# A change to a kernel

A Trainium2 kernel in Tile. Each change is traced through the code before it is run; then its result is given, and at the end why.

## The inputs

From the reference program:

~~~python
kernel_name = 'mk_seq_postln_d1_jaxref_r4_43dfb8'
~~~

The reference program's inputs, by name, type and shape:

~~~text
L0_attn_x: float32 [8, 1024, 256]
L0_attn_Wq: float32 [256, 1024]
L0_attn_bq: float32 [1024]
L0_attn_Wk: float32 [256, 1024]
L0_attn_bk: float32 [1024]
L0_attn_Wv: float32 [256, 1024]
L0_attn_bv: float32 [1024]
L0_attn_Wo: float32 [1024, 256]
L0_attn_bo: float32 [256]
L0_ffn_in_proj_w: float32 [768, 256]
L0_ffn_in_proj_b: float32 [768]
L0_ffn_out_proj_w: float32 [256, 256]
L0_ffn_out_proj_b: float32 [256]
L0_ffn_ln1_g: float32 [256]
L0_ffn_ln1_b: float32 [256]
L0_ffn_ln2_g: float32 [256]
L0_ffn_ln2_b: float32 [256]
L0_ffn_wg: float32 [256, 8]
L0_ffn_w1: float32 [8, 256, 1024]
L0_ffn_b1: float32 [8, 1024]
L0_ffn_w2: float32 [8, 1024, 256]
L0_ffn_b2: float32 [8, 256]
~~~

## The kernel

This version passes the check below. Parts that the changes do not touch are left out, as marked.

~~~python
from contextlib import ExitStack
import concourse.bass as bass
import concourse.tile as tile
from concourse import mybir
from concourse.masks import make_identity, make_upper_triangular
from concourse._compat import with_exitstack
FP = mybir.dt.float32
BF = mybir.dt.bfloat16
I32 = mybir.dt.int32
ET = mybir.EngineType
AF = mybir.ActivationFunctionType
ALU = mybir.AluOpType
AX = mybir.AxisListType
PSUM = bass.MemoryType.PSUM
P = 128
D = 256
DC = D // P
H1, C1 = 16, 64
HID = H1 * C1
L, N = 8, 1024
NT = L * N // P
NJ = N // P
E, FF = 8, 1024
FC = FF // P
CAP = L * N // E
RW = 2 * D + 1
EARLY = 2
EPS = 1e-5
MASKED = 1e30
@with_exitstack
def fused_kernel(ctx: ExitStack, tc: tile.TileContext, a: dict, out: bass.AP):
    nc = tc.nc
    const = ctx.enter_context(tc.tile_pool(name="const", bufs=1))
    small = ctx.enter_context(tc.tile_pool(name="small", bufs=4))
    ident = const.tile([P, P], FP, name="ident")
    make_identity(nc, ident)
    mhalf = const.tile([P, 1], FP, name="mhalf")
    nc.gpsimd.memset(mhalf, -0.5)
    dram = ctx.enter_context(tc.tile_pool(name="dram", bufs=1, space=bass.MemoryType.DRAM))
    x1_d = dram.tile([L * N, D], FP, name="x1_d")
    rows_d = dram.tile([L * N, RW], FP, name="rows_d")
    def norm_scalars(r):
        st = small.tile([P, 6], FP, name="st")
        nc.vector.bn_stats(out=st, in_=r)
        mv = small.tile([P, 2], FP, name="mv")
        nc.vector.bn_aggr(out=mv, in_=st)
        ve = small.tile([P, 1], FP, name="ve")
        nc.gpsimd.tensor_scalar(ve, mv[:, 1:2], EPS, None, ALU.add)
        rs = small.tile([P, 1], FP, name="rs")
        nc.gpsimd.tensor_tensor(rs, ve, mhalf, ALU.pow)
        return mv[:, 0:1], rs
    phase_a(tc, a, ident, x1_d, norm_scalars)
    late = ctx.enter_context(tc.tile_pool(name="late", bufs=1))
    keep = {
        "w12": late.tile([P, DC, E, D], FP, name="w12"),
        "acc": late.tile([P, E, D], FP, name="acc"),
        "hot": late.tile([P, E, NT], FP, name="hot"),
        "gain": late.tile([P, D], FP, name="gain"),
        "red": late.tile([P, NT], FP, name="red"),
    }
    constants(nc, late, keep)
    nc.scalar.dma_start(keep["gain"], a["ln2_g"].partition_broadcast(P))
    phase_b(tc, a, ident, x1_d, rows_d, keep, norm_scalars)
    phase_c(tc, a, ident, rows_d, keep, out)
def constants(nc, late, keep):
    def new(name, shape):
        keep[name] = late.tile(shape, FP, name=name)
        return keep[name]
    def count(name, shape, pattern, base, step):
        nc.gpsimd.iota(
            new(name, shape), pattern=pattern, base=base, channel_multiplier=step, allow_small_or_imprecise_dtypes=True
        )
    nc.gpsimd.memset(new("ones", [P, P]), 1.0)
    make_upper_triangular(nc, new("before", [P, P]), val=1.0, diag=False)
    rank = new("rank", [P, E])
# ... lines 76 to 81 left out
    count("place", [P, NT], [[P, NT]], 0, 1)
    count("column", [P, P], [[1, P]], 0, 0)
    nc.gpsimd.memset(new("quarter", [P, 1]), 0.25 * EPS)
def phase_a(tc, a, ident, x1_d, norm_scalars):
    nc = tc.nc
    G = 4
    NR = 4
    with (
        tc.tile_pool(name="aw", bufs=1) as wp,
        tc.tile_pool(name="ax", bufs=2) as xp,
        tc.tile_pool(name="ae", bufs=8) as ep,
        tc.tile_pool(name="aone", bufs=1) as op,
        tc.tile_pool(name="apair", bufs=3, space=PSUM) as pq,
        tc.tile_pool(name="aps", bufs=1, space=PSUM) as pps,
        tc.manual_schedule(),
    ):
# ... lines 98 to 100 left out
        def load(t):
            xT = xp.tile([P, DC, P], FP, name="xT")
            nc.sync.dma_start(xT, xT_d[:, :, t * P : (t + 1) * P])
            xT_of[t] = xT
        load(0)
        w, bias = {}, {}
        for n in ("k", "q", "v"):
            w[n] = wp.tile([P, DC, HID], FP, name=f"w{n}")
            nc.sync.dma_start(w[n], a[f"W{n}"].rearrange("(c p) f -> p c f", p=P))
        for n in ("k", "q"):
            bias[n] = wp.tile([P, HID], FP, name=f"b{n}")
            nc.scalar.dma_start(bias[n], a[f"b{n}"].partition_broadcast(P))
        nc.vector.tensor_scalar(bias["q"], bias["q"], C1**-0.5, None, ALU.mult)
        bv = wp.tile([P, HID // P], FP, name="bv")
        nc.scalar.dma_start(bv, a["bv"].rearrange("(c p) -> p c", p=P), allow_slow_non_contiguous=True)
        wo = wp.tile([P, HID // P, D], FP, name="wo")
        nc.sync.dma_start(wo, a["Wo"].rearrange("(c p) d -> p c d", p=P))
        bo = wp.tile([P, D], FP, name="bo")
        nc.scalar.dma_start(bo, a["bo"].partition_broadcast(P))
        sel = wp.tile([P, 4, 32], BF, name="sel")
        late = wp.tile([P, 32], BF, name="late")
        tri = ep.tile([P, 2, 512], FP, name="e")[:, 0, 0:P]
        nc.gpsimd.memset(tri, -MASKED)
        nc.gpsimd.affine_select(
            out=tri, in_=tri, pattern=[[-1, P]], compare_op=ALU.is_gt, fill=0.0, base=0, channel_multiplier=1
        )
        for u in range(4):
# ... lines 128 to 130 left out
        HH = HID // 2
        lim = {}
        for n, big in (("hi", 3e38), ("lo", -3e38)):
            lim[n] = wp.tile([P, HH], FP, name=f"lim_{n}")
            nc.vector.memset(lim[n], big)
            nc.vector.memset(lim[n].rearrange("p (h c) -> p h c", c=C1)[:, :, 0:1], -big)
        odd = wp.tile([P, 1], FP, name="odd")
        nc.vector.tensor_reduce(odd, ident.rearrange("p (t s) -> p s t", s=2)[:, 1, :], AX.X, ALU.add)
        minus = wp.tile([P, 4], FP, name="minus")
# ... lines 140 to 144 left out
        for i in range(2):
            Ls.append(wp.tile([P, 16, 4, 32], FP, name=f"L{i}"))
            R = wp.tile([P, 4, 8, C1], FP, name=f"R{i}")
            nc.gpsimd.memset(R, 0.0)
            Rs.append(R)
            V = wp.tile([P, 2, H1, 4, 32], FP, name=f"V{i}")
# ... lines 151 to 154 left out
        def preset(i):
            nc.vector.tensor_copy(Ls[i], minus[:, None, :, None].to_broadcast([P, 16, 4, 32]))
        preset(0)
        event = wp.tile([1, 1], FP, name="event")
        wait = mybir.DependencyInfo(mybir.DependencyClass.Sync, mybir.DependencyReason.DATA)
        nd = wp.tile([P, 2, HID], FP, name="nd")
        state = {}
        def proj_k(t, half):
            if half == 0:
                state["k", t] = xp.tile([P, HID], FP, name="k")
            k = state["k", t]
            cols = slice(half * 512, half * 512 + 512)
            ps = pps.tile([P, 512], FP, name="ps")
            for c in range(DC):
                nc.tensor.matmul(ps, xT_of[t][:, c, :], w["k"][:, c, cols], start=c == 0, stop=c == DC - 1)
            nc.vector.tensor_tensor(k[:, cols], ps, bias["k"][:, cols], ALU.add)
        def proj_v(t, half):
            if half == 0:
                state["vT", t] = op.tile([P, HID // P, P], FP, name="vT")
            vT = state["vT", t]
            ps = pps.tile([P, 512], FP, name="ps")
# ... lines 176 to 191 left out
        def spread_v(t, ww, part):
            src = state["vT", t].rearrange("p i (w u a b) -> p i w u a b", w=2, u=4, a=4)
            V = Vs[ww].rearrange("p j (i r) u (a b) -> p j i r u a b", r=2, a=4)
            for qd in (2 * part, 2 * part + 1):
                for aa in range(4):
                    nc.vector.tensor_copy(
                        V[32 * aa : 32 * aa + 32, qd % 2, :, qd // 2, :, aa, 0:4],
                        src[32 * qd : 32 * qd + 32, :, ww, :, aa, :],
                    )
        def proj_q(t, half):
            if half == 0:
                state["qm", t] = xp.tile([P, 2, HID], FP, name="qm")
            qm = state["qm", t]
            cols = slice(half * 512, half * 512 + 512)
            ps = pps.tile([P, 512], FP, name="ps")
            for c in range(DC):
                nc.tensor.matmul(ps, xT_of[t][:, c, :], w["q"][:, c, cols], start=c == 0, stop=c == DC - 1)
            nc.vector.scalar_tensor_tensor(
                qm[:, 0, cols], ps, C1**-0.5, bias["q"][:, cols], ALU.mult, ALU.add
            )
        def extrema(t, half):
            k = state["k", t]
            cols = slice(half * HH, half * HH + HH)
            hi = op.tile([P, HH], FP, name="hi")
            nc.vector.tensor_tensor_scan(hi, lim["hi"], k[:, cols], 0.0, ALU.min, ALU.max)
            lo = op.tile([P, HH], FP, name="lo")
            nc.vector.tensor_tensor_scan(lo, lim["lo"], k[:, cols], 0.0, ALU.max, ALU.min)
            state["hilo", t, half] = hi, lo
        def maxima(t, half):
            qm = state["qm", t]
            hi, lo = state["hilo", t, half]
            cols = slice(half * HH, half * HH + HH)
            nc.vector.tensor_tensor(hi, hi, qm[:, 0, cols], ALU.mult)
            nc.vector.tensor_tensor(lo, lo, qm[:, 0, cols], ALU.mult)
            nc.vector.tensor_tensor(qm[:, 1, cols], hi, lo, ALU.max)
        def build(t, r):
# ... lines 228 to 230 left out
            R = Rs[r % 2].rearrange("(x b s) c h i -> x b s c (h i)", b=4, s=2)
# ... lines 232 to 246 left out
        def gather(r):
            one = nc.gpsimd.memset(event, 0.0)
            for _, dma in state["moved"]:
                tc.add_manual_dep(one.ins, dma.ins.name, wait, reason="operands")
            state["ready", r % 2] = one, state["moved"]
        def scores(t, c, which):
# ... lines 253 to 255 left out
            pair = [pq.tile([P, 2, 512], FP, name="pair") for _ in range(2)]
# ... lines 257 to 271 left out
            for x, h in enumerate(heads):
                for u in range(4):
# ... lines 274 to 283 left out
                    tc.add_manual_dep(one.ins, ready.ins.name, wait, reason="operands")
# ... lines 285 to 288 left out
            for i in range(2):
                e = ep.tile([P, 2, 512], FP, name="e")
# ... lines 291 to 293 left out
        def sums(t, c, which):
            ww = c // 4
            h0 = (c % 4) * G
            ps = pps.tile([P, 512], FP, name="sum")
# ... lines 298 to 319 left out
            if which == 0:
                state["S", t, c] = xp.tile([P, 4, G, C1], FP, name="S")
            S = state["S", t, c]
# ... lines 323 to 334 left out
        def divide(t, part):
            if part == 0:
                state["att", t] = op.tile([P, HID], FP, name="att")
            att = state["att", t]
            cols = slice(part * 256, part * 256 + 256)
            nc.vector.reciprocal(att[:, cols], nd[:, 1, cols])
            nc.vector.tensor_tensor(att[:, cols], att[:, cols], nd[:, 0, cols], ALU.mult)
        def store(t):
            nc.sync.dma_start(x1_d[t * P : (t + 1) * P, :], state["x1o", t])
        def turn(t, half):
            if half == 0:
                state["attT", t] = op.tile([P, HID // P, P], FP, name="attT")
            att, attT = state["att", t], state["attT", t]
            ps = pps.tile([P, 512], FP, name="ps")
            for i in range(4):
                c = 4 * half + i
                nc.tensor.transpose(ps[:, i * P : (i + 1) * P], att[:, c * P : (c + 1) * P], ident)
            nc.scalar.copy(attT[:, 4 * half : 4 * half + 4, :], ps)
        def residual(t):
            xr = xp.tile([P, D], FP, name="xr")
            nc.sync.dma_start(xr, x_d[:, t, :])
            state["xr", t] = xr
        def residual_bias(t):
            xr = state["xr", t]
            nc.vector.tensor_tensor(xr, xr, bo, ALU.add)
        def output(t, half):
            attT = state["attT", t]
            if half == 0:
                state["po", t] = pps.tile([P, 512], FP, name="ps")
            ps = state["po", t]
            for c in range(4 * half, 4 * half + 4):
                nc.tensor.matmul(
                    ps[:, :D], attT[:, c, :], wo[:, c, :], start=c == 0, stop=c == HID // P - 1
                )
            if half == 1:
                r = op.tile([P, D], FP, name="r")
                nc.vector.tensor_tensor(r, ps[:, :D], state["xr", t], ALU.add)
                state["r", t] = r, norm_scalars(r)
        def normal(t):
            r, (mean, rs) = state["r", t]
            o = xp.tile([P, D], FP, name="x1o")
            nc.vector.tensor_scalar(o, r, mean, rs, ALU.subtract, ALU.mult)
            state["x1o", t] = o
# ... lines 378 to 381 left out
        after = {4: ("-", turn, 0), 5: ("-", turn, 1)}
# ... lines 383 to 399 left out
        def side(t, job):
            if job is None:
                return
            which, fn, *args = job
            tt = t + {"+": 1, "": 0, "-": -1, "--": -2}[which]
            if 0 <= tt < NT:
                fn(tt, *args)
# ... lines 407 to 421 left out
        before = None
        for t in range(NT + 1):
            live, more = t < NT, t + 1 < NT
            for c in range(8):
                if live:
                    scores(t, c, 2)
                if c % 2 == 1 and (live and c < 7 or more):
                    gather((c + 1) // 2 % 4)
                if before is not None:
                    sums(*before, 1)
                    before = None
                if c == 0 and more:
                    load(t + 1)
                if live and c % 2 == 0 and c < 6:
                    build(t, c // 2 + 1)
                elif c == 6 and more:
                    build(t + 1, 0)
                if c == 4 and t > 1:
                    store(t - 2)
                for job in fill_a.get(c, ()):
# ... lines 442 to 445 left out
                if live:
                    scores(t, c, 1)
                    sums(t, c, 0)
                    before = (t, c)
                for job in fill_b.get(c, ()):
                    side(t, job)
                side(t, after.get(c))
        normal(NT - 1)
        store(NT - 1)
def phase_b(tc, a, ident, x1_d, rows_d, keep, norm_scalars):
    nc = tc.nc
    HW = 64
    B = P // L
    NB = P // B
    with (
        tc.tile_pool(name="bw", bufs=1) as wp,
        tc.tile_pool(name="bgroup", bufs=2) as gp,
        tc.tile_pool(name="bx", bufs=3) as xp,
        tc.tile_pool(name="bwork", bufs=2) as kp,
        tc.tile_pool(name="bsc", bufs=2, space=PSUM) as p2,
        tc.tile_pool(name="bps", bufs=1, space=PSUM) as p1,
        tc.tile_pool(name="bfill", bufs=3, space=PSUM) as pf,
        tc.manual_schedule(),
    ):
        wi = wp.tile([P, DC, 3 * D], FP, name="wi")
        nc.scalar.dma_start(wi, a["in_wT"].rearrange("(c p) f -> p c f", p=P))
        bqk = wp.tile([P, 4], FP, name="bqk")
# ... lines 473 to 475 left out
        for n in ("in_b_v", "out_b", "ln1_g", "ln1_b", "ln2_b"):
            rows[n] = wp.tile([P, D], FP, name=f"row_{n}")
            nc.scalar.dma_start(rows[n], a[n].partition_broadcast(P))
        wout = wp.tile([P, DC, D], FP, name="wout")
        nc.sync.dma_start(wout, a["out_wT"].rearrange("(c p) f -> p c f", p=P))
        wg = wp.tile([P, DC, E], FP, name="wg")
        nc.sync.dma_start(wg, a["wg"].rearrange("(c p) e -> p c e", p=P))
        b1 = wp.tile([P, FC, E], FP, name="b1")
        nc.sync.dma_start(b1, a["b1T"].rearrange("(c p) e -> p c e", p=P))
        w12, acc = keep["w12"], keep["acc"]
        nc.gpsimd.memset(acc, 0.0)
        nc.sync.dma_start(acc[0:1].rearrange("p e d -> p (e d)"), a["b2"].rearrange("(o e) d -> o (e d)", o=1))
        rep = wp.tile([P, L, B], BF, name="rep")
        other = wp.tile([P, L, B], BF, name="other")
        nc.vector.memset(rep, 0.0)
        nc.vector.memset(other, 0.0)
        for h in range(2):
            r = slice(h * HW, h * HW + B)
            nc.vector.tensor_copy(rep[r], ident[r, None, r].to_broadcast([B, L, B]))
            nc.vector.tensor_scalar(other[r], rep[r], -1.0, MASKED, ALU.add, ALU.mult)
        G = {}
        x1_v = x1_d.rearrange("(l j p) d -> j p l d", p=P, j=NJ)
        rows_v = rows_d.rearrange("(l j p) d -> j p l d", p=P, j=NJ)
        hot_v = keep["hot"].rearrange("p e (l j) -> p j l e", j=NJ)
        red_v = keep["red"].rearrange("p (l j) -> p j l", j=NJ)
        def load_x(j):
            G["x", j] = xp.tile([P, L, D], FP, name="x")
            nc.sync.dma_start(G["x", j], x1_v[j])
        def turn_x(j, l0):
            if l0 == 0:
                G["xT", j] = wp.tile([P, DC, NB, L, B], FP, name="xT")
                G["qk", j] = gp.tile([P, DC, 2, N], FP, name="qk")
            ps = pf.tile([P, 512], FP, name="fill")
            for l in range(2):
                for c in range(DC):
                    n = 2 * l + c
                    nc.tensor.transpose(
                        ps[:, n * P : (n + 1) * P], G["x", j][:, l0 + l, c * P : (c + 1) * P], ident
                    )
            for l in range(2):
                nc.vector.tensor_copy(
                    G["xT", j][:, :, :, l0 + l, :],
                    ps[:, l * D : (l + 1) * D].rearrange("p (c b n) -> p c b n", c=DC, n=B),
                )
        def project_qk(j, c, which, half):
            xT = G["xT", j].rearrange("p c b l n -> p c (b l n)")
            cols = slice(half * 512, half * 512 + 512)
            ch = which * DC + c
            ps = pf.tile([P, 512], FP, name="fill")
            for d in range(DC):
                nc.tensor.matmul(
                    ps, wi[:, d, ch * P : (ch + 1) * P], xT[:, d, cols], start=d == 0, stop=d == DC - 1
                )
            nc.scalar.activation(
                G["qk", j][:, c, which, cols],
                ps,
                AF.Identity,
# ... lines 533 to 535 left out
        def project_v(j, b0):
            xT = G["xT", j].rearrange("p c b l n -> p c b (l n)")
            if b0 == 0:
                G["v", j] = gp.tile([P, NB, D], FP, name="v")
            ps = pf.tile([P, 512], FP, name="fill")
            for b in range(2):
                for d in range(DC):
                    nc.tensor.matmul(
                        ps[:, b * D : (b + 1) * D],
                        xT[:, d, b0 + b, :],
# ... lines 546 to 549 left out
            nc.vector.tensor_tensor(
                G["v", j][:, b0 : b0 + 2, :],
                ps.rearrange("p (b d) -> p b d", b=2),
                rows["in_b_v"][:, None, :].to_broadcast([P, 2, D]),
                ALU.add,
            )
        def scores(j, c, ib):
            qk = G["qk", j]
            sc = p2.tile([P, 2, 512], FP, name="sc")
            prs = [slice(h * HW, (h + 1) * HW) for h in range(2)]
            for h in range(2):
                nc.tensor.matmul(
                    sc[:, h, :].rearrange("p (b k) -> p b k", b=4),
                    rep[prs[h]].rearrange("p l n -> p (l n)"),
                    other[prs[h]].rearrange("p l n -> p (l n)")[:, None, :].to_broadcast([HW, 4, P]),
                    start=True,
                    stop=False,
                    skip_group_check=True,
                )
            for b in range(4):
                cols = slice((4 * ib + b) * P, (4 * ib + b + 1) * P)
                for h in range(2):
                    nc.tensor.matmul(
                        sc[:, h, b * P : (b + 1) * P],
                        qk[prs[h], c, 0, cols],
                        qk[prs[h], c, 1, cols],
                        start=False,
                        stop=b == 3,
                        skip_group_check=True,
                    )
            mx = kp.tile([P, 8], FP, name="mx")
            nc.vector.tensor_reduce(mx, sc.rearrange("p h (b k) -> p (h b) k", b=4), AX.X, ALU.max)
            nc.vector.tensor_scalar(mx, mx, -1.0, None, ALU.mult)
            s = kp.tile([P, 8, P], FP, name="s")
            sm = kp.tile([P, 8], FP, name="sm")
            return sc, mx, s, sm
        def weights(state, half):
            sc, mx, s, sm = state
            for g in range(4 * half, 4 * half + 4):
                nc.scalar.activation(
                    s[:, g, :],
                    sc[:, g // 4, (g % 4) * P : (g % 4 + 1) * P],
                    AF.Exp,
                    bias=mx[:, g : g + 1],
                    accum_out=sm[:, g : g + 1],
                )
        def normed(state):
            sc, mx, s, sm = state
            nc.vector.reciprocal(sm, sm)
            nc.vector.tensor_tensor(s, s, sm[:, :, None].to_broadcast([P, 8, P]), ALU.mult)
        def turn_s(state):
            pt, s = state[0], state[2]
            for g in range(8):
                nc.tensor.transpose(pt[:, g // 4, (g % 4) * P : (g % 4 + 1) * P], s[:, g, :], ident)
            sT = kp.tile([P, 8, P], FP, name="sT")
            nc.scalar.copy(sT, pt)
            return sT
        def weighted(j, c, ib, sT):
            if c == 0 and ib == 0:
                G["oT", j] = gp.tile([P, DC, L, P], FP, name="oT")
            ps = pf.tile([P, 512], FP, name="fill")
            for b in range(4):
                for h in range(2):
                    ch = (2 * c + h) * HW
                    nc.tensor.matmul(
                        ps[h * HW : (h + 1) * HW, b * P : (b + 1) * P],
                        G["v", j][:, 4 * ib + b, ch : ch + HW],
                        sT[:, 4 * h + b, :],
                        start=True,
                        stop=True,
                        skip_group_check=True,
                    )
            nc.scalar.copy(
                G["oT", j][:, c, :, 64 * ib : 64 * ib + 64].rearrange("p l (b n) -> p b l n", n=B),
                ps.rearrange("p (b l n) -> p b l n", b=4, n=B),
            )
        def residual(j, l0):
            xb = kp.tile([P, 2, D], FP, name="xb")
            nc.gpsimd.tensor_tensor(
                xb, G["x", j][:, l0 : l0 + 2, :], rows["out_b"][:, None, :].to_broadcast([P, 2, D]), ALU.add
            )
            return xb
        def output(j, l0):
            xb = residual(j, l0)
            ps = pf.tile([P, 512], FP, name="fill")
            for l in range(2):
                for c in range(DC):
                    nc.tensor.matmul(
                        ps[:, l * D : (l + 1) * D],
                        G["oT", j][:, c, l0 + l, :],
                        wout[:, c, :],
                        start=c == 0,
                        stop=c == DC - 1,
                    )
            r = kp.tile([P, 2, D], FP, name="r")
            nc.vector.tensor_tensor(r, ps.rearrange("p (l d) -> p l d", l=2), xb, ALU.add)
            G["r", j, l0] = r, [norm_scalars(r[:, l, :]) for l in range(2)]
        def normal(j, l0):
            r, sc = G["r", j, l0]
            yx = kp.tile([P, 2, 2 * D], FP, name="yx")
            y = yx[:, :, :D]
            G["y", j, l0] = y
            for l in range(2):
                nc.vector.tensor_scalar(y[:, l, :], r[:, l, :], sc[l][0], sc[l][1], ALU.subtract, ALU.mult)
            both = [P, 2, D]
            for n, op in (("ln1_g", ALU.mult), ("ln1_b", ALU.add)):
                nc.gpsimd.tensor_tensor(y, y, rows[n][:, None, :].to_broadcast(both), op)
            nc.gpsimd.tensor_tensor(
                yx[:, :, D:], G["x", j][:, l0 : l0 + 2, :], rows["ln2_b"][:, None, :].to_broadcast(both), ALU.add
            )
            nc.sync.dma_start(rows_v[j][:, l0 : l0 + 2, : 2 * D], yx)
        def turn_y(j, l0):
            y = G["y", j, l0]
            ps = pf.tile([P, 512], FP, name="fill")
            for l in range(2):
                for c in range(DC):
                    n = 2 * l + c
                    nc.tensor.transpose(
                        ps[:, n * P : (n + 1) * P], y[:, l, c * P : (c + 1) * P], ident
                    )
            yT = kp.tile([P, 4, P], FP, name="yT")
            nc.scalar.copy(yT, ps)
            G["yT", j, l0] = yT
        def logits(j, l0):
            yT = G["yT", j, l0]
            ps = pf.tile([P, 512], FP, name="fill")
            for l in range(2):
                for c in range(DC):
                    nc.tensor.matmul(
                        ps[:, l * E : (l + 1) * E],
                        yT[:, 2 * l + c, :],
                        wg[:, c, :],
                        start=c == 0,
                        stop=c == DC - 1,
                    )
            if l0 == 0:
                G["lg", j] = kp.tile([P, L, E], FP, name="lg")
            nc.vector.tensor_copy(
                G["lg", j][:, l0 : l0 + 2, :], ps[:, : 2 * E].rearrange("p (l e) -> p l e", l=2)
            )
        def over_experts(v):
            return v[:, :, None].to_broadcast([P, L, E])
        def exps(j):
            lg = G["lg", j]
            top = kp.tile([P, L], FP, name="top")
            nc.vector.tensor_reduce(top, lg, AX.X, ALU.max)
            nc.vector.tensor_tensor(lg, lg, over_experts(top), ALU.subtract)
            nc.scalar.activation(lg, lg, AF.Exp)
        def choice(j):
            lg = G["lg", j]
            total = kp.tile([P, L], FP, name="total")
            nc.vector.tensor_reduce(total, lg, AX.X, ALU.add)
            nc.vector.reciprocal(total, total)
            nc.vector.tensor_tensor(lg, lg, over_experts(total), ALU.mult)
            gate = kp.tile([P, L, 1], FP, name="gate")
            nc.vector.tensor_reduce(gate[:, :, 0], lg, AX.X, ALU.max)
            nc.sync.dma_start(rows_v[j][:, :, 2 * D :], gate, allow_slow_non_contiguous=True)
            rank = keep["rank"][:, None, :].to_broadcast([P, L, E])
            nc.vector.tensor_tensor(lg, lg, over_experts(gate[:, :, 0]), ALU.is_equal)
            nc.vector.tensor_tensor(lg, lg, rank, ALU.mult)
            nc.vector.tensor_reduce(red_v[:, j], lg, AX.X, ALU.max)
            nc.vector.tensor_tensor(hot_v[:, j], rank, over_experts(red_v[:, j]), ALU.is_equal)
        def load_expert(e, piece, w1=True):
            f0 = piece * 2 * P
            G["we", e, piece] = []
            for n in ("w1", "w2") if w1 else ("w2",):
                w = kp.tile([P, 2, D], FP, name=n)
                src = a["w1T" if n == "w1" else n][e, f0 : f0 + 2 * P, :]
                nc.sync.dma_start(w, src.rearrange("(c p) d -> p c d", p=P))
                G["we", e, piece].append(w)
        def expert(e, piece):
            w1, w2 = G["we", e, piece]
            if piece == 0:
                G["pw", e] = p1.tile([P, 512], FP, name="pw")
            pw = G["pw", e]
            for i in range(2):
                fc = piece * 2 + i
                for d in range(DC):
                    nc.tensor.matmul(
                        pw[:, d * D : (d + 1) * D],
                        w1[:, i, d * P : (d + 1) * P],
                        w2[:, i, :],
                        start=fc == 0 and d == 0,
                        stop=fc == FC - 1,
                        skip_group_check=True,
                    )
            expert_bias(e, piece)
            if piece == 3:
                nc.scalar.copy(w12[:, :, e, :], pw.rearrange("p (c d) -> p c d", c=DC))
            following = 4 * e + piece + 2
            if following < 4 * EARLY:
                load_expert(*divmod(following, 4))
        def expert_bias(e, piece):
            for i in range(2):
                fc = piece * 2 + i
                nc.vector.scalar_tensor_tensor(
                    acc[:, e, :], G["we", e, piece][-1][:, i, :], b1[:, fc, e : e + 1], acc[:, e, :], ALU.mult, ALU.add
                )
        def fills(j):
            o = [[], [], [], []]
            nxt, prv = j + 1, j - 1
            N = nxt < NJ
            O = prv >= 0
            X = 0 <= j < E - EARLY
            def put(part, ok, fn, *args):
                if ok:
                    o[part].append((fn, *args))
            put(0, N, turn_x, nxt, 0)
            put(0, N, turn_x, nxt, 2)
            put(0, N, turn_x, nxt, 4)
            put(0, O, output, prv, 0)
            put(0, N, turn_x, nxt, 6)
            put(0, O, output, prv, 2)
            put(0, X, expert_bias, EARLY + j, 0)
            put(0, O, normal, prv, 0)
            put(0, N, project_qk, nxt, 0, 0, 0)
            put(1, O, normal, prv, 2)
            put(1, O, turn_y, prv, 0)
            put(1, O, output, prv, 4)
            put(1, N, project_qk, nxt, 0, 0, 1)
            put(1, O, logits, prv, 0)
            put(1, O, normal, prv, 4)
            put(1, O, turn_y, prv, 2)
            put(1, X, expert_bias, EARLY + j, 1)
            put(1, N, project_v, nxt, 0)
            put(1, O, logits, prv, 2)
            put(1, N, project_qk, nxt, 0, 1, 0)
            put(2, O, turn_y, prv, 4)
            put(2, O, output, prv, 6)
            put(2, N, project_qk, nxt, 0, 1, 1)
            put(2, O, logits, prv, 4)
            put(2, O, normal, prv, 6)
            put(2, X, expert_bias, EARLY + j, 2)
            put(2, N, project_v, nxt, 2)
            put(2, N, project_qk, nxt, 1, 0, 0)
            put(2, N, project_v, nxt, 4)
            put(3, O, turn_y, prv, 6)
            put(3, N, project_qk, nxt, 1, 0, 1)
            put(3, N, project_v, nxt, 6)
            put(3, O, logits, prv, 6)
            put(3, O, exps, prv)
            put(3, X, expert_bias, EARLY + j, 3)
            put(3, N, project_qk, nxt, 1, 1, 0)
            put(3, O, choice, prv)
            put(3, N, project_qk, nxt, 1, 1, 1)
            if j == NJ - 1:
                for n in range(4):
                    for i in range(EARLY):
                        k = EARLY * n + i
                        put(n, True, expert, *divmod(k, 4))
            return o
        before = None
        for j in range(-1, NJ + 1):
            if j < 0:
                load_x(0)
                load_x(1)
            parts = fills(j)
            for n in range(4):
                work = list(parts[n])
                def some(k):
                    for _ in range(k):
                        if work and not (n == 0 and before and work[0][0] is output):
                            fn, *args = work.pop(0)
                            fn(*args)
                live = 0 <= j < NJ
                if live:
                    if j < E - EARLY:
                        load_expert(EARLY + j, n, False)
                    if j == NJ - 2 and n > 1:
                        load_expert(0, n - 2)
                    c, ib = divmod(n, 2)
# ... lines 821 to 833 left out
                if live:
                    before = j, c, ib, st
                if n == 2 and 0 <= j and j + 2 < NJ:
                    load_x(j + 2)
def phase_c(tc, a, ident, rows_d, keep, out):
    nc = tc.nc
    ST = CAP // P
    Q = 4
    NQ = NT // Q
    with (
        tc.tile_pool(name="cone", bufs=1) as op,
        tc.tile_pool(name="cwork", bufs=4) as kp,
        tc.tile_pool(name="crow", bufs=5) as gp,
        tc.tile_pool(name="cnorm", bufs=3) as np_,
        tc.tile_pool(name="cexp", bufs=3) as xp,
        tc.tile_pool(name="cp", bufs=3, space=PSUM) as pp,
        tc.tile_pool(name="cw", bufs=1, space=PSUM) as pw,
        tc.tile_pool(name="cq", bufs=4, space=PSUM) as pq,
        tc.manual_schedule(),
    ):
        hot, red, first, place = keep["hot"], keep["red"], keep["first"], keep["place"]
        flat = hot.rearrange("p e t -> p (e t)")
        def new(name, shape=(P, NT)):
            return op.tile(list(shape), FP, name=name)
        def tt(o, x, y, alu):
            nc.vector.tensor_tensor(o, x, y, alu)
        ex = {}
        def load(e):
            if e < E:
                ex[e] = [xp.tile([P, FC, D], FP, name=n) for n in ("w1", "w2")]
                for tile_, n in zip(ex[e], ("w1T", "w2")):
                    nc.sync.dma_start(tile_, a[n][e].rearrange("(c p) d -> p c d", p=P))
        def expert(e, fc):
            w1, w2 = ex[e]
            if fc == 0:
                ex["w", e] = pw.tile([P, DC * D], FP, name="pw")
# ... lines 870 to 883 left out
        def some(k):
            for _ in range(k):
                if pieces:
                    expert(*pieces.pop(0))
        for e in range(EARLY, EARLY + 3):
            load(e)
        p_in = pp.tile([P, 512], FP, name="ps")
        nc.tensor.matmul(p_in, keep["before"], flat, start=True, stop=True)
        p_tot = pp.tile([P, 512], FP, name="ps")
        nc.tensor.matmul(p_tot, keep["ones"], flat, start=True, stop=True)
        slot = new("slot")
# ... lines 895 to 906 left out
        p_over = pp.tile([P, 512], FP, name="ps")
        nc.tensor.matmul(p_over[:, :NT], keep["before"], over, start=True, stop=True)
        nc.tensor.matmul(p_over[:, NT : 2 * NT], keep["ones"], over, start=True, stop=True)
# ... lines 910 to 917 left out
        nc.vector.tensor_tensor_scan(skip, keep["ones"][:, :E], free, 0.0, ALU.mult, ALU.add)
# ... lines 919 to 932 left out
        ALL = [P, NT, E]
# ... lines 934 to 955 left out
        K, KD = 8, 2
        p_tok = pq.tile([P, 512], FP, name="pr")
        column = keep["column"]
        for k in range(NT // K):
            ts = slice(K * k, K * k + K)
            is_low = np_.tile([P, K, P], BF, name="is_low")
# ... lines 962 to 967 left out
            is_high = np_.tile([P, K, NT], BF, name="is_high")
# ... lines 969 to 974 left out
            both = np_.tile([P, K, 2, NT], BF, name="both")
# ... lines 976 to 995 left out
        token = op.tile([P, NT], I32, name="token")
# ... lines 997 to 1003 left out
        gap = op.tile([1, 1], FP, name="gap")
        def gather(q, i):
            if i == 0:
                st["g", q] = gp.tile([P, Q, RW], FP, name="g")
            t = Q * q + i
            nc.gpsimd.indirect_dma_start(
                out=st["g", q][:, i, :],
                out_offset=None,
                in_=rows_d,
                in_offset=bass.IndirectOffsetOnAxis(ap=token[:, t : t + 1], axis=0),
            )
        def turned(q, pair):
            g = st["g", q]
            pt = pp.tile([P, 512], FP, name="ps")
            for i in range(2):
                for c in range(DC):
                    n = 2 * i + c
                    nc.tensor.transpose(
                        pt[:, n * P : (n + 1) * P], g[:, 2 * pair + i, c * P : (c + 1) * P], ident
                    )
            xT = kp.tile([P, 4, P], FP, name="xT")
            nc.scalar.copy(xT, pt)
            st["xT", q, pair] = xT
        def product(q, pair):
            e = Q * q // ST
            xT = st["xT", q, pair]
            pr = pq.tile([P, 512], FP, name="pr")
# ... lines 1031 to 1049 left out
        def spread(q, k, i, row):
            turn = q + 1 + k
            if turn not in moments:
                moments[turn] = kp.tile([P, 2, Q, 2], FP, name="mv"), set()
            moments[turn][1].add(k)
            s6 = kp.tile([P, 6], FP, name="s6")
            nc.vector.bn_stats(out=s6, in_=row)
            nc.vector.bn_aggr(out=moments[turn][0][:, k, i, :], in_=s6)
        def blend(q, pair):
            g, pr = st["g", q], st["pr", q, pair]
            if pair == 0:
                st["gate", q] = kp.tile([P, Q], FP, name="gate")
                tt(st["gate", q], g[:, :, 2 * D], valid[:, Q * q : Q * q + Q], ALU.mult)
                st["z", q] = np_.tile([P, Q, D], FP, name="z")
# ... lines 1064 to 1074 left out
        def roots(turn):
            if turn in moments:
                mv, ks = moments[turn]
                mv = mv[:, min(ks) : max(ks) + 1]
                h = kp.tile([P, 2, Q], FP, name="h")[:, : len(ks)]
                nc.scalar.activation(h, mv[:, :, :, 1], AF.Sqrt, bias=keep["quarter"], scale=0.25)
                st["h", turn] = mv, h, min(ks)
        def scales(turn):
            if turn in moments:
                mv, h, k0 = st["h", turn]
                n = mv.shape[1]
                ve = kp.tile([P, 2, Q], FP, name="ve")[:, :n]
                rs = kp.tile([P, 2, Q], FP, name="rs")[:, :n]
                nm = kp.tile([P, 2, Q], FP, name="nm")[:, :n]
# ... lines 1089 to 1093 left out
                for k in range(n):
                    st["scale", k0 + k, turn - 1 - k0 - k] = rs[:, k], nm[:, k]
        def normed(k, q):
            src, dst = st["zn"[k], q], np_.tile([P, Q, D], FP, name="no"[k])
            rs, nm = st["scale", k, q]
            for i in range(Q):
                nc.scalar.activation(
                    dst[:, i, :], src[:, i, :], AF.Identity, bias=nm[:, i : i + 1], scale=rs[:, i : i + 1]
                )
            st["no"[k], q] = dst
        def join(q):
            n = st["n", q]
            tt(n, n, keep["gain"][:, None, :].to_broadcast([P, Q, D]), ALU.mult)
            tt(n, n, st["g", q][:, :, D : 2 * D], ALU.add)
            for i in range(Q):
                spread(q, 1, i, n[:, i, :])
        def scatter(q, i):
# ... lines 1111 to 1119 left out
            for others in scattered:
                tc.declare_no_dep(one.ins, others.ins, reason="rows of their own")
            scattered.append(one)
        order = [
            (gather, -2, 0),
# ... lines 1125 to 1144 left out
        for r in range(-2, NQ + 2):
            for fn, d, *args in order:
                if d is None:
                    fn(*args or (r,))
                elif 0 <= r - d < NQ:
                    if fn is normed:
                        fn(*args, r - d)
                    else:
                        fn(r - d, *args)
def kernel(**inputs):
# ... lines 1155 to 1158 left out
    at = {n[len("L0_attn_") :]: x for n, x in v.items() if n.startswith("L0_attn_")}
    ff = {n[len("L0_ffn_") :]: x for n, x in v.items() if n.startswith("L0_ffn_")}
    x = at["x"].reshape(L * N, D)
    arrays = {
# ... lines 1163 to 1165 left out
        "bo": at["bo"],
        "in_wT": ff["in_proj_w"].T,
        "in_b_qk": ff["in_proj_b"][: 2 * D],
        "in_b_v": ff["in_proj_b"][2 * D :],
        "out_wT": ff["out_proj_w"].T,
        "out_b": ff["out_proj_b"],
        "w1T": ff["w1"].transpose(0, 2, 1),
        "w2": ff["w2"],
        "b1T": ff["b1"].T,
        "b2": ff["b2"],
        **{n: ff[n] for n in ("wg", "ln1_g", "ln1_b", "ln2_g", "ln2_b")},
    }
    for n in ("q", "k", "v"):
# ... lines 1179 to 1182 left out
    aps = {
        n[len("in_") :]: nc.dram_tensor(n, w.shape, mybir.dt.from_np(w.dtype), kind="ExternalInput").ap()
        for n, w in arrays.items()
    }
    out = nc.dram_tensor("out", (L * N, D), FP, kind="ExternalOutput").ap()
    with tile.TileContext(nc) as tc:
        fused_kernel(tc, aps, out)
    r = run(nc, [arrays], core_ids=[0])
    return r.results[0]["out"].reshape(L, N, D)
~~~

## The check

Each version is built for the chip and then run in the instruction-level simulator with its race detector on. The run must end, and the outputs must be finite and agree with the reference within bounds. A version can fail by a data race, a semaphore race, a deadlock, NaN or inf, wrong values, a read of memory that it has not written, or a refusal by the build. The simulator fills memory that was never written with NaN and refuses most reads of bytes that still belong to an earlier tile. Tile gives a tile its slot at its first write; tiles of one tag take their slots in the order in which the code first writes them, while other ready work may be reordered; a deadlock over slots is found when the kernel is built. The race detector takes semaphore waits and drains, with what follows from them, as order. Queue order serves between TensorE's matmuls and transposes, except in the row-tile case below; on another engine it does not order a compute instruction's write after an earlier compute instruction's read, whatever the distance. It also counts as data races, when nothing orders them, two engines on one PSUM bank and 32-partition quadrant, reads included; two matmuls from different row tiles of one tiling mode into one bank and quadrant; and two Pool instructions in which different Q7 cores both read or both write the same 16 partitions, the cores being counted from each operand's start partition. A wait on an engine's compute instruction covers its earlier compute instructions. Most reads of SBUF or PSUM bytes last written under another tensor's name are refused, padding included.

## Change 1, to the kernel above

~~~diff
--- before.py
+++ after.py
@@ -39,14 +39,15 @@
     dram = ctx.enter_context(tc.tile_pool(name="dram", bufs=1, space=bass.MemoryType.DRAM))
     x1_d = dram.tile([L * N, D], FP, name="x1_d")
     rows_d = dram.tile([L * N, RW], FP, name="rows_d")
-    def norm_scalars(r):
+    def norm_scalars(r, rs=None):
         st = small.tile([P, 6], FP, name="st")
         nc.vector.bn_stats(out=st, in_=r)
         mv = small.tile([P, 2], FP, name="mv")
         nc.vector.bn_aggr(out=mv, in_=st)
         ve = small.tile([P, 1], FP, name="ve")
         nc.gpsimd.tensor_scalar(ve, mv[:, 1:2], EPS, None, ALU.add)
-        rs = small.tile([P, 1], FP, name="rs")
+        if rs is None:
+            rs = small.tile([P, 1], FP, name="rs")
         nc.gpsimd.tensor_tensor(rs, ve, mhalf, ALU.pow)
         return mv[:, 0:1], rs
     phase_a(tc, a, ident, x1_d, norm_scalars)
@@ -476,8 +477,14 @@
         for n in ("in_b_v", "out_b", "ln1_g", "ln1_b", "ln2_b"):
             rows[n] = wp.tile([P, D], FP, name=f"row_{n}")
             nc.scalar.dma_start(rows[n], a[n].partition_broadcast(P))
-        wout = wp.tile([P, DC, D], FP, name="wout")
-        nc.sync.dma_start(wout, a["out_wT"].rearrange("(c p) f -> p c f", p=P))
+        wout = wp.tile([P, DC, D + E], FP, name="wout")
+        nc.sync.dma_start(wout[:, :, :D], a["out_wT"].rearrange("(c p) f -> p c f", p=P))
+        outw = wp.tile([P, DC, D], FP, name="outw")
+        nc.sync.dma_start(outw, a["out_w"].rearrange("(c p) f -> p c f", p=P))
+        cols = {}
+        for n in ("ln1_g", "ln1_b", "out_b"):
+            cols[n] = wp.tile([P, DC], FP, name=f"col_{n}")
+            nc.scalar.dma_start(cols[n], a[n].rearrange("(c p) -> p c", p=P), allow_slow_non_contiguous=True)
         wg = wp.tile([P, DC, E], FP, name="wg")
         nc.sync.dma_start(wg, a["wg"].rearrange("(c p) e -> p c e", p=P))
         b1 = wp.tile([P, FC, E], FP, name="b1")
@@ -498,6 +505,43 @@
         rows_v = rows_d.rearrange("(l j p) d -> j p l d", p=P, j=NJ)
         hot_v = keep["hot"].rearrange("p e (l j) -> p j l e", j=NJ)
         red_v = keep["red"].rearrange("p (l j) -> p j l", j=NJ)
+        ww = wp.tile([P, DC, 3, E], FP, name="ww")
+        wrow = wp.tile([P, 2, E], FP, name="wrow")
+        def column(n):
+            return cols[n][:, :, None].to_broadcast([P, DC, E])
+        def center():
+            w = ww[:, :, 0, :]
+            nc.vector.tensor_tensor(w, wg, column("ln1_g"), ALU.mult)
+            ps = pf.tile([P, 512], FP, name="fill")
+            for c in range(DC):
+                nc.tensor.matmul(ps[:, :E], keep["ones"], w[:, c, :], start=c == 0, stop=c == DC - 1)
+            mean = wp.tile([P, E], FP, name="mean")
+            nc.vector.tensor_scalar(mean, ps[:, :E], 1.0 / D, None, ALU.mult)
+            nc.vector.tensor_tensor(w, w, mean[:, None, :].to_broadcast([P, DC, E]), ALU.subtract)
+            nc.vector.tensor_tensor(ww[:, :, 1, :], w, column("out_b"), ALU.mult)
+            nc.vector.tensor_tensor(ww[:, :, 2, :], wg, column("ln1_b"), ALU.mult)
+        def beside():
+            ps = pf.tile([P, 512], FP, name="fill")
+            for k in range(DC):
+                for c in range(DC):
+                    nc.tensor.matmul(
+                        ps[:, k * E : (k + 1) * E],
+                        outw[:, c, k * P : (k + 1) * P],
+                        ww[:, c, 0, :],
+                        start=c == 0,
+                        stop=c == DC - 1,
+                    )
+            sums = ps[:, DC * E : (DC + 2) * E]
+            for c in range(DC):
+                nc.tensor.matmul(
+                    sums,
+                    keep["ones"],
+                    ww[:, c, 1:, :].rearrange("p k e -> p (k e)"),
+                    start=c == 0,
+                    stop=c == DC - 1,
+                )
+            nc.vector.tensor_copy(wout[:, :, D:], ps[:, : DC * E].rearrange("p (k e) -> p k e", k=DC))
+            nc.vector.tensor_copy(wrow, sums.rearrange("p (k e) -> p k e", k=2))
         def load_x(j):
             G["x", j] = xp.tile([P, L, D], FP, name="x")
             nc.sync.dma_start(G["x", j], x1_v[j])
@@ -512,6 +556,9 @@
                     nc.tensor.transpose(
                         ps[:, n * P : (n + 1) * P], G["x", j][:, l0 + l, c * P : (c + 1) * P], ident
                     )
+            xl = kp.tile([P, 4, P], FP, name="xl")
+            nc.scalar.copy(xl, ps)
+            G["xl", j, l0] = xl
             for l in range(2):
                 nc.vector.tensor_copy(
                     G["xT", j][:, :, :, l0 + l, :],
@@ -629,26 +676,45 @@
                 xb, G["x", j][:, l0 : l0 + 2, :], rows["out_b"][:, None, :].to_broadcast([P, 2, D]), ALU.add
             )
             return xb
-        def output(j, l0):
-            xb = residual(j, l0)
+        def logits_x(j, l0):
+            if l0 == 0:
+                G["lg", j] = xp.tile([P, L, E], FP, name="lg")
             ps = pf.tile([P, 512], FP, name="fill")
             for l in range(2):
                 for c in range(DC):
                     nc.tensor.matmul(
-                        ps[:, l * D : (l + 1) * D],
-                        G["oT", j][:, c, l0 + l, :],
-                        wout[:, c, :],
+                        ps[:, l * E : (l + 1) * E],
+                        G["xl", j, l0][:, 2 * l + c, :],
+                        ww[:, c, 0, :],
                         start=c == 0,
                         stop=c == DC - 1,
                     )
-            r = kp.tile([P, 2, D], FP, name="r")
-            nc.vector.tensor_tensor(r, ps.rearrange("p (l d) -> p l d", l=2), xb, ALU.add)
-            G["r", j, l0] = r, [norm_scalars(r[:, l, :]) for l in range(2)]
+            nc.vector.tensor_tensor(
+                G["lg", j][:, l0 : l0 + 2, :],
+                ps[:, : 2 * E].rearrange("p (l e) -> p l e", l=2),
+                wrow[:, 0:1, :].to_broadcast([P, 2, E]),
+                ALU.add,
+            )
+        def output(j, l):
+            if l == 0:
+                G["rs", j] = gp.tile([P, L], FP, name="rs")
+            if l % 2 == 0:
+                G["r", j, l] = kp.tile([P, 2, D], FP, name="r"), residual(j, l), []
+            r, xb, scalars = G["r", j, l - l % 2]
+            r, xb = r[:, l % 2, :], xb[:, l % 2, :]
+            ps = pf.tile([P, 512], FP, name="fill")
+            for c in range(DC):
+                nc.tensor.matmul(
+                    ps[:, : D + E], G["oT", j][:, c, l, :], wout[:, c, :], start=c == 0, stop=c == DC - 1
+                )
+            nc.vector.tensor_tensor(r, ps[:, :D], xb, ALU.add)
+            lg = G["lg", j][:, l, :]
+            nc.vector.tensor_tensor(lg, ps[:, D : D + E], lg, ALU.add)
+            scalars.append(norm_scalars(r, G["rs", j][:, l : l + 1]))
         def normal(j, l0):
-            r, sc = G["r", j, l0]
+            r, _, sc = G["r", j, l0]
             yx = kp.tile([P, 2, 2 * D], FP, name="yx")
             y = yx[:, :, :D]
-            G["y", j, l0] = y
             for l in range(2):
                 nc.vector.tensor_scalar(y[:, l, :], r[:, l, :], sc[l][0], sc[l][1], ALU.subtract, ALU.mult)
             both = [P, 2, D]
@@ -658,39 +724,12 @@
                 yx[:, :, D:], G["x", j][:, l0 : l0 + 2, :], rows["ln2_b"][:, None, :].to_broadcast(both), ALU.add
             )
             nc.sync.dma_start(rows_v[j][:, l0 : l0 + 2, : 2 * D], yx)
-        def turn_y(j, l0):
-            y = G["y", j, l0]
-            ps = pf.tile([P, 512], FP, name="fill")
-            for l in range(2):
-                for c in range(DC):
-                    n = 2 * l + c
-                    nc.tensor.transpose(
-                        ps[:, n * P : (n + 1) * P], y[:, l, c * P : (c + 1) * P], ident
-                    )
-            yT = kp.tile([P, 4, P], FP, name="yT")
-            nc.scalar.copy(yT, ps)
-            G["yT", j, l0] = yT
-        def logits(j, l0):
-            yT = G["yT", j, l0]
-            ps = pf.tile([P, 512], FP, name="fill")
-            for l in range(2):
-                for c in range(DC):
-                    nc.tensor.matmul(
-                        ps[:, l * E : (l + 1) * E],
-                        yT[:, 2 * l + c, :],
-                        wg[:, c, :],
-                        start=c == 0,
-                        stop=c == DC - 1,
-                    )
-            if l0 == 0:
-                G["lg", j] = kp.tile([P, L, E], FP, name="lg")
-            nc.vector.tensor_copy(
-                G["lg", j][:, l0 : l0 + 2, :], ps[:, : 2 * E].rearrange("p (l e) -> p l e", l=2)
-            )
         def over_experts(v):
             return v[:, :, None].to_broadcast([P, L, E])
         def exps(j):
             lg = G["lg", j]
+            nc.vector.tensor_tensor(lg, lg, over_experts(G["rs", j]), ALU.mult)
+            nc.vector.tensor_tensor(lg, lg, wrow[:, None, 1, :].to_broadcast([P, L, E]), ALU.add)
             top = kp.tile([P, L], FP, name="top")
             nc.vector.tensor_reduce(top, lg, AX.X, ALU.max)
             nc.vector.tensor_tensor(lg, lg, over_experts(top), ALU.subtract)
@@ -754,43 +793,47 @@
             def put(part, ok, fn, *args):
                 if ok:
                     o[part].append((fn, *args))
+            last = not N and not X and not 0 <= j < NJ
+            put(0, j < 0, center)
             put(0, N, turn_x, nxt, 0)
             put(0, N, turn_x, nxt, 2)
+            put(0, j < 0, beside)
+            put(0, N, logits_x, nxt, 0)
             put(0, N, turn_x, nxt, 4)
+            put(0, N, logits_x, nxt, 2)
             put(0, O, output, prv, 0)
             put(0, N, turn_x, nxt, 6)
-            put(0, O, output, prv, 2)
+            put(0, O, output, prv, 1)
+            put(0, N, logits_x, nxt, 4)
             put(0, X, expert_bias, EARLY + j, 0)
             put(0, O, normal, prv, 0)
             put(0, N, project_qk, nxt, 0, 0, 0)
+            put(0, N, logits_x, nxt, 6)
+            put(0, O, output, prv, 2)
+            put(1, O, output, prv, 3)
+            put(1, N, project_qk, nxt, 0, 0, 1)
             put(1, O, normal, prv, 2)
-            put(1, O, turn_y, prv, 0)
             put(1, O, output, prv, 4)
-            put(1, N, project_qk, nxt, 0, 0, 1)
-            put(1, O, logits, prv, 0)
-            put(1, O, normal, prv, 4)
-            put(1, O, turn_y, prv, 2)
             put(1, X, expert_bias, EARLY + j, 1)
             put(1, N, project_v, nxt, 0)
-            put(1, O, logits, prv, 2)
+            put(1, O, output, prv, 5)
             put(1, N, project_qk, nxt, 0, 1, 0)
-            put(2, O, turn_y, prv, 4)
+            put(1, O, normal, prv, 4)
             put(2, O, output, prv, 6)
             put(2, N, project_qk, nxt, 0, 1, 1)
-            put(2, O, logits, prv, 4)
-            put(2, O, normal, prv, 6)
+            put(2, O, output, prv, 7)
             put(2, X, expert_bias, EARLY + j, 2)
             put(2, N, project_v, nxt, 2)
+            put(2, O and not last, normal, prv, 6)
             put(2, N, project_qk, nxt, 1, 0, 0)
             put(2, N, project_v, nxt, 4)
-            put(3, O, turn_y, prv, 6)
+            put(3, O, exps, prv)
             put(3, N, project_qk, nxt, 1, 0, 1)
             put(3, N, project_v, nxt, 6)
-            put(3, O, logits, prv, 6)
-            put(3, O, exps, prv)
             put(3, X, expert_bias, EARLY + j, 3)
+            put(3, O, choice, prv)
+            put(3, last, normal, prv, 6)
             put(3, N, project_qk, nxt, 1, 1, 0)
-            put(3, O, choice, prv)
             put(3, N, project_qk, nxt, 1, 1, 1)
             if j == NJ - 1:
                 for n in range(4):
@@ -1168,6 +1211,7 @@
         "in_b_qk": ff["in_proj_b"][: 2 * D],
         "in_b_v": ff["in_proj_b"][2 * D :],
         "out_wT": ff["out_proj_w"].T,
+        "out_w": ff["out_proj_w"],
         "out_b": ff["out_proj_b"],
         "w1T": ff["w1"].transpose(0, 2, 1),
         "w2": ff["w2"],
~~~

### Trace

1. The hunks in order:
- `norm_scalars(r, rs=None)`: the Pool `pow` may write a caller's slice.
- Weights: `wout` becomes [P, 2, 264]; `outw`, three `cols` tiles and their DMAs are new.
- `ww`, `wrow`, `center`, `beside`: new, using "fill" banks from `pf` (3 slots).
- `turn_x`: adds `xl` (tag in `kp`, 2 slots) by a ScalarE copy.
- `logits_x`, `output`: `lg` moves to `xp` (3 slots), `rs` is in `gp` (2 slots), and `output` handles one l with 264 columns.
- `normal`: drops `G["y"]`. `turn_y` and `logits` are removed. `exps` gains a multiply and an add.
- `fills`: new order and `last`. `arrays`: `out_w`.

2. Algebra. Is the new logit the old one? The old one is ((r-mean)*rs*g + b)·wg. `center` forms w = wg*g, sums it over 256 rows with `keep["ones"]` and both c, scales by 1/D, and subtracts. Since (r-mean)·w = r·(w - mean(w)), r·w_c is right. The input r is x + o@out_wT + out_b. The x part comes from `logits_x`, out_b·w_c from `wrow[:, 0:1, :]`, and the o part from columns D: of `wout`. `exps` multiplies by rs and adds `wrow[:, None, 1, :]`, which is ln1_b·wg. All terms are present once.

3. Is `beside` transposed correctly? A matmul gives lhsT.T @ rhs. `outw[:, c, k*P:(k+1)*P]` has output-feature rows c*P+p and input-feature columns, so the result is sum over dout of out_w[dout, din]*w_c[dout, e], placed on partition din of chunk k. `wout[:, c, :]` wants din on partitions, the same chunking as `G["oT", j][:, c, l, :]`. The copy takes ps columns 0..15 as (k e); `sums` is columns 16..31 as (k e) with k=2. Both match.

4. PSUM flags. Each `start=c == 0` clears the bits of the whole bank; does this damage an open group? In `beside`, k=0 runs c=0,1 to its end, then k=1, then `sums`. No group is open when another starts, and clearing keeps the data. `logits_x` closes l=0 before l=1. `output` has a single group of 264 columns, 1056 bytes, inside one 2 KiB bank.

5. Two readers of one bank: `nc.scalar.copy(xl, ps)` and two `nc.vector.tensor_copy(... ps ...)`. Reads by two engines in one bank and quadrant count as a race. Does something order them? Both accesses are to the one tile `ps`, and the framework orders any same-bank pair of two engines within a tensor, not only writes against reads. The manual schedule fixes only each engine's own order, and nothing printed switches off dependencies here. In `output` and `beside` both PSUM reads are on VectorE, so no second engine is involved.

6. Layout of `xl`: chunk n = 2*l+c is written by the transpose, and `G["xl", j, l0][:, 2 * l + c, :]` reads the same. K is the feature and M the token; rhs `ww[:, c, 0, :]` has row c*P+p. The output is [P tokens, E].

7. `xl` slots. In part 0 the j=-1 sequence is center, turn 0 (slot 0), turn 2 (slot 1), beside, logits_x 0, turn 4, logits_x 2, turn 6, logits_x 4, project_qk, logits_x 6. Turn 4 needs xl0 released, and logits_x 0 precedes it. Turn 6 needs xl2 released, and logits_x 2 precedes it. At j=0, turn 0 reuses the slot of xl4, read by logits_x 4 earlier. With j=3 the outputs in between do not change that order. No cycle appears.

8. `lg` slots. Iteration j first writes lg[j+1] in `logits_x(nxt, 0)`, while lg[j] waits and lg[j-1] is still used by output, exps and choice. That is three live with three slots. The previous owner, lg[j-2], ended in `choice` at part 3 of iteration j-1. At j=7, N is false and nothing is allocated; at j=8 lg[7] is consumed.

9. `rs`, `r`, `xb`, `mv`. `G["rs", j]` is first written at l=0, and columns 0..7 are all written by output 7 in part 2; `exps` in part 3 reads them all. Its two slots alternate. `r`: outputs 0,1, normal 0, outputs 2,3, normal 2, outputs 4,5, normal 4, outputs 6,7, normal 6. Output 4 reuses r0's slot after normal 0, so two slots suffice. At most two `mv` tiles wait before each normal, with four slots. For j=8 normal 6 follows choice, and no later output needs its slots. The Pool write of `rs[:, l:l+1]` starts at partition 0 over 128, so each core keeps its own 16 partitions. Pool uses no PSUM operand in the new lines.

10. `G["r", j, l]` is a tuple (r, xb, scalars); for l=1 `G["r", j, 0]` is looked up and the list is appended to. `normal` unpacks three items and reads sc[0], sc[1], both present since output l0+1 precedes every normal l0.

11. Does the output guard still protect oT? `work[0][0] is output` stops the FIFO in part 0 while `before` is set, and every output of part 0 stays behind it. The lines with the `some` counts, 821 to 833, are left out, so how a part is drained is not judged. The x slot: `load_x(j + 2)` at n==2 reuses x[j-1], last read by normal(prv, 6) in part 2; only j=8 moves it to part 3, where no load follows.

12. First reads. `wout[:, c, :]` including D: is first read at j=1, while `beside` writes D: at j=-1 and the DMA writes :D. `wrow` is written by `beside` before logits_x 0. `ww` planes 0, 1, 2 are written by `center`. `keep["ones"]` is filled by `constants`, and `a["out_w"]` is in `arrays`. Does `cols` the dict collide with local slices? Those in `project_qk` and `scores` are function locals; `column` reads the enclosing dict.

13. Legality. `wrow[:, None, 1, :]` gives [P,1,E] broadcast to [P,8,E]. `ps[:, D : D + E]` with `lg` has one PSUM input, within the Trainium skill's limit on VectorE's PSUM inputs (PSUM page). All is FP32, and all starts are at partition 0.

14. Space in phase B per partition: late about 30 KiB, bw about 25, gp about 64, xp about 25, kp about 44, the rest about 2. This is about 190 KiB against about 208. `yT` leaves as `xl` enters, so net growth is about 2.5 KiB. PSUM is still 4+1+3 banks.

15. Rounding. The logits are summed in another order in fp32. A top-1 choice could flip only where two logits nearly tie at about 1e-6; `gate` and the `is_equal` test use the same values, so they stay consistent. This is possible but slight.

16. Weighing. No certain fault was found. The riskiest new access is the ScalarE read of `ps` in `turn_x` beside the VectorE reads, closed by the same-tensor bank ordering on the tile `ps`; the rounding of logits near ties comes next. The forecast is that the version should pass.

Verdict before the run: it passes the check (chance of passing: 84 in 100).

### Result

The version passed the check. It also gave the right result on a Trainium2 chip.

## Why change 1 passed

A near version deadlocked:

~~~text
DeadlockException: Deadlock detected!
Tile lg_70519 (needed by I-70525, InstTensorTensor from kernel.py::692) is waiting for a slot of tag 'lg' (without tag= or offset=, a tile's tag is its name) of pool 'bgroup' (bufs=2); all of that tag's slots are held by lg_70064, lg_70212.
Tile fill_70561 (needed by I-70562, InstMatmult from kernel.py::707) is waiting for a slot of tag 'fill' (without tag= or offset=, a tile's tag is its name) of pool 'bfill' (bufs=3); all of that tag's slots are held by fill_70520, fill_70542, fill_70551.
If the tiles on a line above must be live at the same time, raise bufs= for their tag or give some of them another tag.
[cut]
~~~

From that version to this one:

~~~diff
--- before.py
+++ after.py
@@ -679,5 +679,5 @@
         def logits_x(j, l0):
             if l0 == 0:
-                G["lg", j] = gp.tile([P, L, E], FP, name="lg")
+                G["lg", j] = xp.tile([P, L, E], FP, name="lg")
             ps = pf.tile([P, 512], FP, name="fill")
             for l in range(2):
~~~

The easiest place to break is the lifetime of `lg`. In iteration j, `put(0, N, logits_x, nxt, 0)` first writes lg[j+1]. At that point lg[j] is already filled by the previous iteration's `logits_x` and is not yet used. lg[j-1] is still needed by `output`, by `exps`, and by `choice` in part 3. Three tiles are therefore live.

`G["lg", j] = xp.tile([P, L, E], FP, name="lg")` draws from pool "bx", whose `bufs=3` holds all three. The slot of lg[j-2] was freed by `choice` in part 3 of iteration j-1.

The near version differs only in `gp.tile`, pool 'bgroup' with bufs=2. Its message shows a third `lg` waiting while two others hold both slots. From the code, this is likely iteration 1: lg[2] is wanted while lg[0] and lg[1] are held, and `choice(0)` comes later in the scheduled order. The 'fill' line is likely a consequence: the PSUM tile of the blocked `logits_x` cannot be drained, and later tiles take the other slots.

The deciding rule comes from the message and the stated slot rule: a tile gets its slot at its first write, so a tag needs as many slots as it has live tiles.

The trace in hindsight. The forecast was right. Step 8 decided it: it counted lg[j+1], lg[j] and lg[j-1] as "three live with three slots" and named `choice` as the end of lg[j-2]. The near version's message confirms that two slots are too few. Step 16 named the `ps` reads in `turn_x` as the riskiest access, while the near run points to the slots of `lg`. The pass settles step 5's doubt about two engines on one bank for the race detector, and step 15's doubt about near ties for the inputs used. Step 11 left the part draining open because of left-out lines; the pass settles that too. The chip run gave the right result.

To carry over. When a tile is moved to be first written in an earlier loop iteration than the one in which its old consumer runs (here two iterations earlier), count the live tiles of its tag at that first write, including the one whose last reader comes later in the same iteration, and compare with `bufs` of the pool it is drawn from.
